# A change to a kernel

A Trainium2 kernel in raw Bass for eight cores. Each change is traced through the code before it is run; then its result is given, and at the end why.

## The inputs

From the reference program:

~~~python
kernel_name = 'mk_prb_d1_jaxref_1024_1c2c69'
def setup_inputs(seed: int = 0):
    np.random.seed(seed)
    _w = jnp.asarray
    def _L0_attn_setup():
        import jax, jax.numpy as jnp
        import numpy as np
        N_HEAD = 16
        key = jax.random.key(seed)
        k1, k2, k3, k4 = jax.random.split(key, 4)
        B, T, C = (2, 2048, 1024)
        x = jax.random.normal(k1, (B, T, C), dtype=jnp.float32)
        W_attn = jax.random.normal(k2, (C, 2 * C), dtype=jnp.float32) * 0.02
        b_attn = jax.random.normal(k3, (2 * C,), dtype=jnp.float32) * 0.02
        head_weights = jax.random.normal(k4, (N_HEAD, C), dtype=jnp.float32) * (1.0 / np.sqrt(C))
        return {'x': x, 'W_attn': W_attn, 'b_attn': b_attn, 'head_weights': head_weights}
    _L0_attn_in = _L0_attn_setup()
    def _L0_ffn_setup():
        import jax, jax.numpy as jnp
        import numpy as np
        B, S, H, E, F = (2, 2048, 1024, 8, 4096)
        key = jax.random.key(seed)
        k1, k2, k3, k4 = jax.random.split(key, 4)
        h = jax.random.normal(k1, (B, S, H), dtype=jnp.float32)
        Wr = jax.random.normal(k2, (H, E), dtype=jnp.float32) / np.sqrt(H)
        W1 = jax.random.normal(k3, (E, H, F), dtype=jnp.float32) / np.sqrt(H)
        W2 = jax.random.normal(k4, (E, F, H), dtype=jnp.float32) / np.sqrt(F)
        return {'h': h, 'Wr': Wr, 'W1': W1, 'W2': W2}
    _L0_ffn_in = _L0_ffn_setup()
    _d = {
        "L0_attn_x": _L0_attn_in["x"],
        "L0_attn_W_attn": _L0_attn_in["W_attn"],
        "L0_attn_b_attn": _L0_attn_in["b_attn"],
        "L0_attn_head_weights": _L0_attn_in["head_weights"],
        "L0_ffn_Wr": _L0_ffn_in["Wr"],
        "L0_ffn_W1": _L0_ffn_in["W1"],
        "L0_ffn_W2": _L0_ffn_in["W2"],
    }
    _x0 = _d["L0_attn_x"]
    _d["L0_attn_x"] = jax.random.normal(jax.random.fold_in(jax.random.key(seed), 1), (4, 4096, 1024), dtype=_x0.dtype)
    del _x0
    return _d
~~~

## The kernel

This version passes the check below. Parts that the changes do not touch are left out, as marked.

~~~python
import contextlib
import numpy as np
import concourse.bass as bass
import concourse.mybir as mybir
from concourse.bass_utils import run_bass_kernel_spmd
F32 = mybir.dt.float32
BF16 = mybir.dt.bfloat16
I32 = mybir.dt.int32
AF = mybir.ActivationFunctionType
ALU = mybir.AluOpType
AX = mybir.AxisListType
P = 128
C = 1024
CG = 8
T_CORE = 2048
NSLOT = 16
HEADS = 16
HS = 64
E = 8
NEG = -1e9
BT = 256
NB = 4096 // BT + 7
NFC = 4
WROWS = E * NFC * P
NSTAGED = 256
BIG = 1.0e6
class Steps:
    def __init__(self, eng, sem):
        self.eng, self.sem, self.n = eng, sem, 0
    def mark(self, ins):
        ins.then_inc(self.sem, 1)
        self.n += 1
    def settle(self):
        self.eng.wait_ge(self.sem, self.n)
CHUNK = 12
def key_chunks(nst):
    out, at = [], 0
    left = -(-nst // CHUNK)
    while left:
        n = nst - at if left == 1 else -(-(nst - at) // (4 * left)) * 4
        out.append((at, n))
        at += n
        left -= 1
    return out
class Unit:
    def __init__(self, j, g0, G, first_of_slot, last_of_slot):
        self.j, self.g0, self.G = j, g0, G
        self.first_of_slot, self.last_of_slot = first_of_slot, last_of_slot
        self.nst = 2 * (j + 1)
        self.chunks = key_chunks(self.nst)
        self.nc = len(self.chunks)
        if self.nc == 1:
            m = max(1, CHUNK // self.nst)
            self.steps = [(i, min(m, G - i), 0) for i in range(0, G, m)]
        else:
            self.steps = [(i, 1, c) for i in range(G) for c in range(self.nc)]
    def col(self, i, c):
        return i * self.nc + c
def attention_units():
    out = []
    for j in range(NSLOT):
        G = 8 if j < 2 else 4 if j < 4 else 2 if j < 8 else 1
        for g0 in range(0, 8, G):
            out.append(Unit(j, g0, G, g0 == 0, g0 + G == 8))
    return out
def build_program():
    nc = bass.Bass("TRN2", target_bir_lowering=False)
    x_seq = nc.dram_tensor("x_seq", [4096, C], F32, kind="ExternalInput").ap()
    w_attn = nc.dram_tensor("w_attn", [C, 2 * C], F32, kind="ExternalInput").ap()
    b_attn = nc.dram_tensor("b_attn", [2 * C], F32, kind="ExternalInput").ap()
    head_w = nc.dram_tensor("head_w", [HEADS, C], F32, kind="ExternalInput").ap()
    wr_in = nc.dram_tensor("wr_in", [C, E], F32, kind="ExternalInput").ap()
    w1_in = nc.dram_tensor("w1_in", [E, C, 4096], F32, kind="ExternalInput").ap()
    w2_in = nc.dram_tensor("w2_in", [E, 4096, C], F32, kind="ExternalInput").ap()
    tri01 = nc.dram_tensor("tri01", [P, P], BF16, kind="ExternalInput").ap()
    iota01 = nc.dram_tensor("iota01", [P, P], BF16, kind="ExternalInput").ap()
    padv = nc.dram_tensor("padv", [P, 1], F32, kind="ExternalInput").ap()
    y_out = nc.dram_tensor("y_out", [T_CORE + BT, C], F32, kind="ExternalOutput").ap()
    q_scr = nc.dram_tensor("q_scratch", [NSLOT * P, C], BF16, kind="Internal").ap()
    hw_b = nc.dram_tensor("hw_bf16", [HEADS, C], BF16, kind="Internal").ap()
    w1_b = nc.dram_tensor("w1_bf16", [WROWS, 8 * C], BF16, kind="Internal").ap()
    w2_b = nc.dram_tensor("w2_bf16", [WROWS, 8 * C], BF16, kind="Internal").ap()
    xp = nc.dram_tensor("xp_scratch", [NB * BT, C], BF16, kind="Internal").ap()
    meta = nc.dram_tensor("meta_scratch", [NB * BT, 2], I32, kind="Internal").ap()
    ga = nc.alloc_sbuf_tensor
    xn_own = ga("xn_own", [P, NSLOT * C], BF16).ap()
    ident = ga("ident", [P, P], BF16).ap()
    iab_i = ga("iab_i", [P, 32], I32).ap()
    msrc = ga("msrc", [P, 64], I32).ap()
    widx = ga("widx", [P, NB * NFC], I32).ap()
    mt = ga("mt", [P, 4 * NB], I32).ap()
    zeros = ga("zeros", [P, C], BF16).ap()
    with contextlib.ExitStack() as attn_stk:
        def big(name, shape, dt):
            return attn_stk.enter_context(nc.sbuf_tensor(name, shape, dt)).ap()
        xn_oth = big("xn_oth", [P, 16 * C], BF16)
        k_fm = big("k_fm", [P, 8 * 4096], BF16)
        mask2 = big("mask2", [P, 2 * P], BF16)
        def xn_tile(pos):
            at = (pos // 2) * C
            return (xn_oth if pos % 2 else xn_own)[:, at:at + C]
        with contextlib.ExitStack() as stk:
            def sb(name, shape, dt):
                return stk.enter_context(nc.sbuf_tensor(name, shape, dt)).ap()
            def ps(name, shape, dt):
                return stk.enter_context(nc.psum_tensor(name, shape, dt)).ap()
            def sem(name):
                return stk.enter_context(nc.semaphore(name))
# ... lines 109 to 126 left out
            k8 = sb("k8", [P, P], F32)
            thr = sb("thr", [P, 64], F32)
            blk_no = sb("blk_no", [P, NB * E], F32)
            row_no = sb("row_no", [P, NB * NFC], F32)
            tri_s = x_st[0][:, 0:P]
            ones_f = x_st[0][:, P:2 * P]
            pre = [x_st[0][:, (2 + r) * P:(3 + r) * P] for r in range(2)]
# ... lines 134 to 136 left out
                                                   for k in range(8)]
            over = x_st[2][:, 0:64]
            later = x_st[2][:, 64:64 + NB * E]
            rows_f = x_st[2][:, 256:256 + NB * NFC]
            m1, m2, gs, grs, wa, wb = [x_st[3][:, 16 * k:16 * k + 16] for k in range(6)]
            iab_f = x_st[3][:, 96:128]
            tot, nblk, start = [x_st[3][:, 128 + E * k:136 + E * k] for k in range(3)]
# ... lines 144 to 171 left out
            with nc.Block() as block:
                @block.sync
                def _(e):
                    for t in range(36):
                        if t >= 4:
                            e.wait_ge(s_xn, t - 3)
                        if t < 32:
                            row = (t // 2 + 16 * (t % 2)) * P
                            e.dma_start(out=x_st[t % 4][:],
                                        in_=x_seq[row:row + P, :]).then_inc(s_x[t % 4], 16)
                        if t >= 4:
                            d = t - 4
                            ib, i = d // 4, d % 4
                            if ib >= 2 and i == 0:
                                e.wait_ge(s_blk, ib - 1)
                            e.dma_start_transpose(
                                out=xnT[ib % 2][:, i * C:(i + 1) * C]
                                .rearrange("q (g t) -> q g t", g=CG),
                                in_=xn_tile(d)).then_inc(s_xt[ib % 2], 16)
                @block.gpsimd
                def _(e):
                    e.memset(eps_t[:], 1e-5).then_inc(s_setup, 1)
                    for half, dest, s_w in ((1, wk_bf, s_wk), (0, wq_bf, s_wq)):
                        for cg in range(CG):
                            e.dma_start(out=dest[:, cg * C:(cg + 1) * C],
                                        in_=w_attn[cg * P:(cg + 1) * P,
                                                   half * C:(half + 1) * C]).then_inc(s_w, 16)
                        if half:
                            e.dma_start(out=tri_bf[:], in_=tri01).then_inc(s_const, 16)
                            e.dma_start(out=padv_sb[:], in_=padv).then_inc(s_const, 16)
                            e.dma_start(out=b_sb[:], in_=b_attn.rearrange("(g p) -> p g", p=P),
                                        allow_slow_non_contiguous=True).then_inc(s_const, 16)
                            e.dma_start(out=wr_bf[:].rearrange("q (g f) -> q g f", g=CG),
                                        in_=wr_in.rearrange("(g p) f -> p g f", p=P)
                                        ).then_inc(s_const, 16)
                    e.memset(ident[:], 0.0).then_inc(s_setup, 1)
                    e.wait_ge(s_setup, 2)
                    e.affine_select(out=ident[:], in_=ident[:], compare_op=ALU.not_equal,
                                    fill=1.0, base=0, pattern=[[-1, P]],
                                    channel_multiplier=1).then_inc(s_setup, 1)
                    e.dma_start(out=hw_b, in_=head_w).then_inc(s_hwb, 16)
                    mv3 = mt[:].rearrange("q (k w) -> q k w", w=2)
                    e.memset(zeros[:], 0.0)
                    e.memset(mt[:], 0).then_inc(s_setup, 1)
                    e.wait_ge(s_setup, 4)
                    e.iota(mv3[:, :, 0:1], [[0, NB], [P, 2], [0, 1]], base=T_CORE,
                           channel_multiplier=1).then_inc(s_setup, 1)
                    e.memset(msrc[:], 0).then_inc(s_setup, 1)
                    e.wait_ge(s_setup, 6)
                    e.dma_start(out=meta.rearrange("(k p) w -> p k w", p=P),
                                in_=mv3).then_inc(s_meta, 16)
                    e.iota(msrc[:].rearrange("q (k w) -> q k w", w=2)[:, :, 0:1],
                           [[P, NSLOT], [0, 2], [0, 1]], base=0,
                           channel_multiplier=1).then_inc(s_rconst, 1)
                    e.iota(k8[:], [[0, NSLOT], [-1, E]], base=E, channel_multiplier=0,
                           allow_small_or_imprecise_dtypes=True)
                    e.iota(thr[:], [[0, E], [BT, 8]], base=0, channel_multiplier=0,
                           allow_small_or_imprecise_dtypes=True)
                    e.iota(blk_no[:], [[1, NB], [0, E]], base=0, channel_multiplier=0,
                           allow_small_or_imprecise_dtypes=True)
                    e.iota(row_no[:], [[0, NB], [P, NFC]], base=0, channel_multiplier=1,
                           allow_small_or_imprecise_dtypes=True)
                    e.wait_ge(s_xn, 32)
                    e.memset(tri_s, 0.0).then_inc(s_rconst, 1)
                    e.wait_ge(s_rconst, 2)
                    e.memset(ones_f, 1.0).then_inc(s_rconst, 1)
                    e.affine_select(out=tri_s, in_=tri_s, compare_op=ALU.is_ge, fill=1.0,
                                    base=0, pattern=[[-1, P]],
                                    channel_multiplier=1).then_inc(s_rconst, 1)
                    e.wait_ge(s_hwb, 16)
                    e.wait_ge(s_meta, 16)
                @block.scalar
                def _(e):
                    def inverse_std(t):
                        e.wait_ge(s_var, t + 1)
                        e.activation(out=lnv[t % 2][:], in_=mv[t % 2][:, 1:2], func=AF.Ln,
                                     bias=eps_t[:]).then_inc(s_ln, 1)
                        e.wait_ge(s_ln, t + 1)
                        e.activation(out=rstd[t % 2][:], in_=lnv[t % 2][:], func=AF.Exp,
                                     scale=-0.5).then_inc(s_rstd, 1)
                    e.wait_ge(s_setup, 1)
                    for t in range(4):
                        inverse_std(t)
                    e.wait_ge(s_bias, 1)
                    for ib in range(8):
                        par = ib % 2
                        for g in range(CG):
                            if g % 2 == 0 and ib < 7:
                                inverse_std(4 * ib + 4 + g // 2)
                            e.wait_ge(s_k, 8 * ib + g + 1)
                            e.activation(out=k_fm[:, g * 4096 + ib * 512: g * 4096 + (ib + 1) * 512],
                                         in_=psK[g % 4][:], func=AF.Identity,
                                         bias=b_sb[:, 8 + g:9 + g]).then_inc(s_kev, 1)
                        if ib >= 2:
                            e.wait_ge(s_qo[par], 32 * (ib // 2))
                        for g in range(CG):
                            e.wait_ge(s_q, 8 * ib + g + 1)
                            e.activation(
                                out=q_st[par][:].rearrange("q (i g t) -> q i g t", i=2, g=CG)
                                [:, :, g, :],
                                in_=psQ[g % 2][:, 0:256].rearrange("q (i t) -> q i t", i=2),
                                func=AF.Identity, bias=bq8[:, g:g + 1],
                                scale=0.125).then_inc(s_qev, 1)
                        e.wait_ge(s_qev, 8 * ib + 8)
                        for i in range(2):
                            j = 2 * ib + i
                            e.dma_start(out=q_scr[j * P:(j + 1) * P, :],
                                        in_=q_st[par][:, i * C:(i + 1) * C]
                                        ).then_inc(s_qo[par], 16)
                    e.wait_ge(s_gz, 1)
                    e.activation(out=ex, in_=zs, func=AF.Exp).then_inc(s_gx, 1)
                    for r in range(2):
                        e.wait_ge(s_qo[r], 128)
                @block.vector
                def _(e):
# ... lines 287 to 313 left out
                    def by_slot(a):
                        return a.rearrange("q (p e) -> q p e", e=E)
                    def spread(a):
                        return a.rearrange("q (p e) -> q p e", e=1).broadcast_to((P, NSLOT, E))
# ... lines 318 to 341 left out
                    first_of(nse, m2)
                    e.tensor_tensor(ind, ind, nse, ALU.add).then_inc(s_sel, 1)
                    e.wait_ge(s_sel, 1)
                    st.mark(e.tensor_scalar(nse, ind, -1.0, -BIG, ALU.add, ALU.mult))
# ... lines 346 to 425 left out
                    st.mark(e.tensor_tensor(same[:, 1:NB], owner[:, 1:NB], owner[:, 0:NB - 1],
                                            ALU.is_equal))
                    st.settle()
                    st.mark(e.tensor_scalar_mul(owner, owner, float(NFC * P)))
                    st.settle()
                    st.mark(e.scalar_tensor_tensor(owner, same, 65536.0, owner, ALU.mult, ALU.add))
                    st.settle()
                    e.tensor_tensor(
                        widx[:].rearrange("q (b f) -> q b f", f=NFC),
                        row_no[:].rearrange("q (b f) -> q b f", f=NFC),
                        owner.rearrange("q (b f) -> q b f", f=1).broadcast_to((P, NB, NFC)),
                        ALU.add)
                @block.tensor
                def _(e):
                    for ib in range(8):
                        xv = xnT[ib % 2][:].rearrange("q (i g t) -> q i g t", i=4, g=CG)
                        e.wait_ge(s_xt[ib % 2], 64 * (ib // 2 + 1))
                        if ib == 0:
                            e.wait_ge(s_wk, 128)
                        for g in range(CG):
                            n = 8 * ib + g
                            if n >= 4:
                                e.wait_ge(s_kev, n - 3)
                            for cg in range(CG):
                                m = e.matmul(psK[g % 4][:],
                                             wk_bf[:, cg * C + g * P: cg * C + (g + 1) * P],
                                             xv[:, :, cg, :],
                                             start=(cg == 0), stop=(cg == CG - 1))
                            m.then_inc(s_k, 1)
                        if ib == 0:
                            e.wait_ge(s_wq, 128)
                            e.wait_ge(s_const, 64)
                        for g in range(CG):
                            n = 8 * ib + g
                            if n >= 2:
                                e.wait_ge(s_qev, n - 1)
                            for cg in range(CG):
                                m = e.matmul(psQ[g % 2][:, 0:256],
                                             wq_bf[:, cg * C + g * P: cg * C + (g + 1) * P],
                                             xv[:, 0:4:2, cg, :],
                                             start=(cg == 0), stop=(cg == CG - 1))
                            m.then_inc(s_q, 1)
                        for i in range(2):
                            j = 2 * ib + i
                            for cg in range(CG):
                                m = e.matmul(psZ[:, j * E:(j + 1) * E], xv[:, 2 * i, cg, :],
                                             wr_bf[:, cg * E:(cg + 1) * E],
                                             start=(cg == 0), stop=(cg == CG - 1))
                        m.then_inc(s_blk, 1)
                    e.wait_ge(s_kev, 64)
                    e.wait_ge(s_sel, 1)
                    e.matmul(psK[0][:, 0:P], tri_s, ind, start=True, stop=True)
                    e.matmul(psK[1][:, 0:P], ones_f, ind, start=True,
                             stop=True).then_inc(s_rank, 1)
        with contextlib.ExitStack() as stk:
            def sb(name, shape, dt):
                return stk.enter_context(nc.sbuf_tensor(name, shape, dt)).ap()
            def ps(name, shape, dt):
                return stk.enter_context(nc.psum_tensor(name, shape, dt)).ap()
            def sem(name):
                return stk.enter_context(nc.semaphore(name))
# ... lines 487 to 493 left out
            probsT = [probsT_r[:, b * 4096:(b + 1) * 4096] for b in range(2)]
            q_slot = [q_r[:, r * C:(r + 1) * C] for r in range(2)]
            hw = [hw_r[:, r * C:(r + 1) * C] for r in range(4)]
            w1 = [k_fm[:, f * 8 * C:(f + 1) * 8 * C] for f in range(NFC)]
            w2 = [probs_r[0][:], probs_r[1][:], probsT_r[:], xn_oth[:, 0:8 * C]]
            xT = [q_r[:].rearrange("q (g t) -> q g t", g=CG),
                  hw_r[:, 0:2 * C].rearrange("q (g t) -> q g t", g=CG)]
# ... lines 501 to 526 left out
            s_xs = sem("b_xn_scattered")
            s_ms = sem("b_meta_scattered")
            s_mt = sem("b_meta_in")
            s_cv = [sem(f"b_weights_cast{r}") for r in range(4)]
            s_zero = sem("b_zero_rows")
            s_w1 = [sem(f"c_w1_in{f}") for f in range(NFC)]
            s_w2 = [sem(f"c_w2_in{f}") for f in range(NFC)]
            s_xT = [sem(f"c_xT_in{r}") for r in range(2)]
            s_hm = sem("c_hidden_mm")
# ... lines 536 to 540 left out
            NU = len(units)
# ... lines 542 to 547 left out
            def steps_at(u, sub):
                if u + 2 >= NU:
                    return []
                n = len(units[u + 2].steps)
                N = 8 * units[u].G
                return [k for k in range(n) if (2 * k + 1) * N // (2 * n) == sub]
            def parts(u):
                G = units[u].G
                for s in range(8 * G):
                    yield s, s // (4 * G), (s // 4) % G, (s // 2) % 2, s % 2
            with nc.Block() as block:
                order = [(u, hd) for u in range(NU) for hd in range(2 * units[u].G)]
                @block.sync
                def _(e):
                    def load_hw(lo, hi):
                        for n in range(lo, hi):
                            u, hd = order[n]
                            un = units[u]
                            h = 2 * (un.g0 + hd % un.G) + hd // un.G
                            if n >= 4:
                                e.wait_ge(s_ev, 2 * (n - 3))
                            e.dma_start(out=hw[n % 4],
                                        in_=hw_b[h:h + 1, :].broadcast_to((P, C))
                                        ).then_inc(s_hw[n % 4], 16)
                    def load_x(j):
                        e.dma_start(out=y_slot[j % 2][:],
                                    in_=x_seq[j * P:(j + 1) * P, :]).then_inc(s_yx[j % 2], 16)
# ... lines 575 to 578 left out
                    for u, un in enumerate(units):
# ... lines 580 to 588 left out
                        for b in range(2):
                            if u:
                                G = units[u - 1].G
# ... lines 592 to 598 left out
                            if u:
                                e.wait_ge(s_pc, pieces_to[u - 1] + 2 * units[u - 1].G * (b + 1))
                            e.dma_start_transpose(
                                out=probsT[b][:, 0:n * P].rearrange("q (n t) -> q n t", t=P),
# ... lines 603 to 607 left out
                        if 4 <= u < 4 + NB:
                            e.dma_start(
                                out=xp[(u - 4) * BT:(u - 3) * BT, :].rearrange(
                                    "(i p) c -> p i c", p=P),
                                in_=zeros[:].rearrange("p (i c) -> p i c", i=1)
                                .broadcast_to((P, 2, C))).then_inc(s_zero, 16)
                    for bk in range(NB):
                        if bk == 0:
                            e.wait_ge(s_xs, 32 * 16)
                            for b in range(2):
                                e.wait_ge(s_s[b], steps_to[NU])
                        elif bk == 1:
                            e.wait_ge(s_ev, pieces_to[NU])
                        else:
                            e.wait_ge(s_hm, 16 * (bk - 1))
                        e.dma_start_transpose(out=xT[bk % 2],
                                              in_=xp[bk * BT:(bk + 1) * BT, :]
                                              ).then_inc(s_xT[bk % 2], 16)
                @block.gpsimd
                def _(e):
                    def stage(k):
                        k -= NSTAGED
                        if k == 0:
                            e.wait_ge(s_zero, 16 * NB)
                        if 0 <= k < 32:
                            e.indirect_dma_start(
                                xp[0:NB * BT, :], bass.IndirectOffsetOnAxis(iab_i[:, k:k + 1], 0),
                                xn_own[:, (k % 16) * C:(k % 16 + 1) * C], None).then_inc(s_xs, 16)
                        elif k >= 32:
                            c = k - 32
                            at = 4 * (c % 16) + 2 * (c // 16)
                            e.indirect_dma_start(
                                meta[0:NB * BT, :], bass.IndirectOffsetOnAxis(iab_i[:, c:c + 1], 0),
                                msrc[:, at:at + 2], None).then_inc(s_ms, 16)
                        else:
                            c = k + NSTAGED
                            if c >= 4:
                                e.wait_ge(s_cv[c % 4], 16 * (c // 4))
                            x, r = c // 32, c % 32
                            if r < 16:
                                g, f = r // 2, 2 * (r % 2)
                                src = w1_in[x, g * P:(g + 1) * P, f * C:(f + 2) * C].rearrange(
                                    "p (f c) -> p f c", f=2)
                                dst = w1_b.rearrange("(x f p) c -> x p f c", x=E, f=NFC)[
                                    x, :, f:f + 2, g * C:(g + 1) * C]
                            else:
                                f, g = (r - 16) // 4, 2 * ((r - 16) % 4)
                                src = w2_in[x, (f * 8 + g) * P:(f * 8 + g + 2) * P, :].rearrange(
                                    "(g p) c -> p g c", p=P)
                                dst = w2_b.rearrange("(x f p) c -> x f p c", x=E, f=NFC)[
                                    x, f, :, g * C:(g + 2) * C].rearrange("p (g c) -> p g c", g=2)
                            e.dma_start(out=dst, in_=src).then_inc(s_cv[c % 4], 16)
                    staged = 0
                    NST = 64 + NSTAGED
                    last_row = e.to_reg(WROWS - 1)
                    def gather(n, which):
                        f = n % NFC
                        table, place, arrived = ((w1_b, w1, s_w1), (w2_b, w2, s_w2))[which]
                        e.indirect_dma_start(
                            place[f], None, table[0:WROWS, :],
                            bass.IndirectOffsetOnAxis(widx[:, n:n + 1], 0),
                            bounds_check=last_row, oob_is_err=False).then_inc(arrived[f], 16)
                    for u, un in enumerate(units):
                        y = y_slot[un.j % 2]
                        for s, b, i, half, part in parts(u):
# ... lines 673 to 680 left out
                            else:
                                e.wait_ge(s_add, n - 1)
                            e.tensor_tensor(dst, dst, y_head[n % 2][:], ALU.add).then_inc(s_add, 1)
                            done = tiles_to[u] + (s // 2 + 1) * un.nst // 2
                            goal = min(NST, NST * max(0, done - 96) // (tiles_to[NU] * 85 // 100))
                            while staged < goal:
                                stage(staged)
                                staged += 1
# ... lines 689 to 694 left out
                            e.dma_start(out=mt[:].rearrange("q (k w) -> q k w", w=2),
                                        in_=meta.rearrange("(k p) w -> p k w", p=P)
                                        ).then_inc(s_mt, 16)
                        if u + 2 < NU and units[u + 2].j == NSLOT - 1 and units[u + 2].g0 % 2:
                            f = units[u + 2].g0 // 2
                            if f == 0:
                                for r in range(4):
                                    e.wait_ge(s_cv[r], NSTAGED // 4 * 16)
                            for b in range(2):
                                e.wait_ge(s_s[b], steps_to[u + 3])
                            gather(f, 0)
                        if u == NU - 2:
                            for f in range(2):
                                for b in range(2):
                                    e.wait_ge(s_tr[b], 16 * (NU - 1 + f))
                                gather(f, 1)
                    e.wait_ge(s_pc, pieces_to[NU])
                    for f in (2, 3):
                        gather(f, 1)
                    for r in range(2):
                        e.wait_ge(s_yo[r], 16 * NSLOT // 2)
                    for n in range(-1, NFC * NB):
                        if n + 1 + NFC < NFC * NB:
                            e.wait_ge(s_hm, 4 * (n + 2))
                            gather(n + 1 + NFC, 0)
                        if n < 0:
                            continue
                        if n + NFC < NFC * NB:
                            e.wait_ge(s_sec, n + 1)
                            gather(n + NFC, 1)
                        if n % NFC == NFC - 1:
                            bk = n // NFC
                            for i in range(2):
                                at = 2 * bk + i
                                e.wait_ge(s_ye, 2 * at + 2)
                                if at:
                                    e.wait_ge(s_sa, 16 * at)
                                e.indirect_dma_start(
                                    y_out[0:T_CORE + BT, :],
                                    bass.IndirectOffsetOnAxis(mt[:, 2 * at:2 * at + 1], 0),
                                    yo[at % 4], None, compute_op=ALU.add).then_inc(s_sa, 16)
                    e.wait_ge(s_sa, 16 * 2 * NB)
                @block.tensor
                def _(e):
# ... lines 739 to 791 left out
                                mm.then_inc(s_pc, 1)
                    def hidden(n):
                        bk, f = n // NFC, n % NFC
                        e.wait_ge(s_w1[f], 16 * (bk + 1))
                        if f == 0:
                            e.wait_ge(s_xT[bk % 2], 16 * (bk // 2 + 1))
                        if n == 0:
                            for b in range(2):
                                e.wait_ge(s_ex[b], steps_to[NU])
                        for fs in range(8):
                            k = fs // 2
                            if n and fs % 2 == 0:
                                e.wait_ge(s_he, 4 * (n - 1) + k + 1)
                            for cg in range(CG):
                                mm = e.matmul(psM[k][:, (fs % 2) * BT:(fs % 2 + 1) * BT],
                                              w1[f][:, cg * C + fs * P: cg * C + (fs + 1) * P],
                                              xT[bk % 2][:, cg, :],
                                              start=(cg == 0), stop=(cg == CG - 1))
                            if fs % 2:
                                mm.then_inc(s_hm, 1)
                    def outputs(n):
                        bk, f = n // NFC, n % NFC
                        e.wait_ge(s_he, 4 * n + 4)
                        e.wait_ge(s_w2[f], 16 * (bk + 1))
                        if n == 0:
                            e.wait_ge(s_ev, pieces_to[NU])
                        elif f == 0:
                            e.wait_ge(s_ye, 4 * bk)
                        for i in range(2):
                            for half in range(2):
                                for fs in range(8):
                                    mm = e.matmul(psF[i][half],
                                                  hid[n % 2][:, fs * BT + i * P: fs * BT + (i + 1) * P],
                                                  w2[f][:, fs * C + half * 512: fs * C + (half + 1) * 512],
                                                  start=(f == 0 and fs == 0),
                                                  stop=(f == NFC - 1 and fs == 7))
                        mm.then_inc(s_sec, 1)
# ... lines 829 to 834 left out
                def _(e):
                    def exps(u, k):
                        un = units[u]
                        i0, m, c = un.steps[k]
                        n = steps_to[u] + k
                        c0, nt = un.chunks[c]
                        for b in range(2):
                            if k == 0 and u >= 2:
                                e.wait_ge(s_tr[b], 16 * (u - 1))
                            e.wait_ge(s_mx[b], n + 1)
                            for i in range(m):
                                col = un.col(i0 + i, c)
                                at = (i0 + i) * un.nst + c0
                                a = e.activation(out=probs[u % 2][b][:, at * P:(at + nt) * P],
                                                 in_=psS[b][:, i * nt * P:(i + 1) * nt * P],
                                                 func=AF.Exp, bias=nM[u % 3][b][:, col:col + 1],
                                                 accum_out=sm[u % 3][b][:, col:col + 1])
                            a.then_inc(s_ex[b], 1)
                        if un.nc > 1 and c == un.nc - 1:
                            lo, hi = un.col(i0, 0), un.col(i0, c)
                            for b in range(2):
                                e.activation(out=fs[u % 3][b][:, lo:hi], in_=nM[u % 3][b][:, lo:hi],
                                             func=AF.Exp, bias=nM[u % 3][b][:, hi:hi + 1],
                                             scale=-1.0).then_inc(s_f[b], 1)
                    for u in range(2):
                        for k in range(len(units[u].steps)):
                            exps(u, k)
                    for u in range(NU):
                        for s in range(8 * units[u].G):
                            for k in steps_at(u, s):
                                exps(u + 2, k)
                    e.wait_ge(s_yo[0], 16 * NSLOT // 2)
                    for n in range(NFC * NB):
                        if n >= 2:
                            e.wait_ge(s_sec, n - 1)
                        for k in range(4):
                            e.wait_ge(s_hm, 4 * n + k + 1)
                            e.activation(out=hid[n % 2][:, k * 512:(k + 1) * 512], in_=psM[k],
                                         func=AF.Relu).then_inc(s_he, 1)
                @block.vector
                def _(e):
                    st = Steps(e, s_step)
                    def maxima(u, k):
# ... lines 878 to 881 left out
                        for b in range(2):
# ... lines 883 to 886 left out
                            if c == 0:
                                e.reduce_max(dst, src, axis=AX.X, negate=True).then_inc(s_mx[b], 1)
                            else:
                                st.mark(e.reduce_max(nmt[b][:], src, axis=AX.X, negate=True))
                                st.settle()
                                e.wait_ge(s_mx[b], n)
                                e.tensor_tensor(dst, nmt[b][:], nM[u % 3][b][:, col - 1:col],
                                                ALU.min).then_inc(s_mx[b], 1)
                    def totals(u, k):
                        un = units[u]
# ... lines 897 to 971 left out
_CACHED = {}
def kernel(L0_attn_x, L0_attn_W_attn, L0_attn_b_attn, L0_attn_head_weights,
# ... lines 974 to 984 left out
    iota = np.tile(np.arange(P, dtype=np.float32), (P, 1)).astype(ml_dtypes.bfloat16)
# ... lines 986 to 1004 left out
        yo = np.asarray(res.results[c]["y_out"], dtype=np.float32)
# ... lines 1006 to 1010 left out
~~~

## The check

Each version is built for the chip and then run in the instruction-level simulator with its race detector on. The run must end, and the outputs must be finite and agree with the reference within bounds. A version can fail by a data race, a semaphore race, a deadlock, NaN or inf, wrong values, a read of memory that it has not written, or a refusal by the build. The simulator fills memory that was never written with NaN and refuses most reads of bytes that still belong to an earlier tile. The race detector takes semaphore waits and drains, with what follows from them, as order. Queue order serves between TensorE's matmuls and transposes, except in the row-tile case below; on another engine it does not order a compute instruction's write after an earlier compute instruction's read, whatever the distance. It also counts as data races, when nothing orders them, two engines on one PSUM bank and 32-partition quadrant, reads included; two matmuls from different row tiles of one tiling mode into one bank and quadrant; and two Pool instructions in which different Q7 cores both read or both write the same 16 partitions, the cores being counted from each operand's start partition. A wait on an engine's compute instruction covers its earlier compute instructions. Most reads of SBUF or PSUM bytes last written under another tensor's name are refused, padding included.

## Change 1, to the kernel above

~~~diff
--- before.py
+++ after.py
@@ -21,8 +21,8 @@
 BT = 256
 NB = 4096 // BT + 7
 NFC = 4
-WROWS = E * NFC * P
-NSTAGED = 256
+WG = 32
+WROWS = E * 2048
 BIG = 1.0e6
 class Steps:
     def __init__(self, eng, sem):
@@ -78,8 +78,6 @@
     y_out = nc.dram_tensor("y_out", [T_CORE + BT, C], F32, kind="ExternalOutput").ap()
     q_scr = nc.dram_tensor("q_scratch", [NSLOT * P, C], BF16, kind="Internal").ap()
     hw_b = nc.dram_tensor("hw_bf16", [HEADS, C], BF16, kind="Internal").ap()
-    w1_b = nc.dram_tensor("w1_bf16", [WROWS, 8 * C], BF16, kind="Internal").ap()
-    w2_b = nc.dram_tensor("w2_bf16", [WROWS, 8 * C], BF16, kind="Internal").ap()
     xp = nc.dram_tensor("xp_scratch", [NB * BT, C], BF16, kind="Internal").ap()
     meta = nc.dram_tensor("meta_scratch", [NB * BT, 2], I32, kind="Internal").ap()
     ga = nc.alloc_sbuf_tensor
@@ -87,9 +85,9 @@
     ident = ga("ident", [P, P], BF16).ap()
     iab_i = ga("iab_i", [P, 32], I32).ap()
     msrc = ga("msrc", [P, 64], I32).ap()
-    widx = ga("widx", [P, NB * NFC], I32).ap()
+    widx = ga("widx", [P, NB * WG], I32).ap()
     mt = ga("mt", [P, 4 * NB], I32).ap()
-    zeros = ga("zeros", [P, C], BF16).ap()
+    zeros = ga("zeros", [P, 512], BF16).ap()
     with contextlib.ExitStack() as attn_stk:
         def big(name, shape, dt):
             return attn_stk.enter_context(nc.sbuf_tensor(name, shape, dt)).ap()
@@ -127,7 +125,6 @@
             k8 = sb("k8", [P, P], F32)
             thr = sb("thr", [P, 64], F32)
             blk_no = sb("blk_no", [P, NB * E], F32)
-            row_no = sb("row_no", [P, NB * NFC], F32)
             tri_s = x_st[0][:, 0:P]
             ones_f = x_st[0][:, P:2 * P]
             pre = [x_st[0][:, (2 + r) * P:(3 + r) * P] for r in range(2)]
@@ -137,7 +134,7 @@
                                                    for k in range(8)]
             over = x_st[2][:, 0:64]
             later = x_st[2][:, 64:64 + NB * E]
-            rows_f = x_st[2][:, 256:256 + NB * NFC]
+            row_no = x_st[2][:, 256:256 + WG]
             m1, m2, gs, grs, wa, wb = [x_st[3][:, 16 * k:16 * k + 16] for k in range(6)]
             iab_f = x_st[3][:, 96:128]
             tot, nblk, start = [x_st[3][:, 128 + E * k:136 + E * k] for k in range(3)]
@@ -229,12 +226,14 @@
                            allow_small_or_imprecise_dtypes=True)
                     e.iota(blk_no[:], [[1, NB], [0, E]], base=0, channel_multiplier=0,
                            allow_small_or_imprecise_dtypes=True)
-                    e.iota(row_no[:], [[0, NB], [P, NFC]], base=0, channel_multiplier=1,
-                           allow_small_or_imprecise_dtypes=True)
                     e.wait_ge(s_xn, 32)
                     e.memset(tri_s, 0.0).then_inc(s_rconst, 1)
                     e.wait_ge(s_rconst, 2)
                     e.memset(ones_f, 1.0).then_inc(s_rconst, 1)
+                    e.iota(row_no[:, 0:16], [[1, 2], [2 * P, CG]], base=0, channel_multiplier=2,
+                           allow_small_or_imprecise_dtypes=True)
+                    e.iota(row_no[:, 16:32], [[P, 16]], base=0, channel_multiplier=1,
+                           allow_small_or_imprecise_dtypes=True)
                     e.affine_select(out=tri_s, in_=tri_s, compare_op=ALU.is_ge, fill=1.0,
                                     base=0, pattern=[[-1, P]],
                                     channel_multiplier=1).then_inc(s_rconst, 1)
@@ -426,14 +425,14 @@
                     st.mark(e.tensor_tensor(same[:, 1:NB], owner[:, 1:NB], owner[:, 0:NB - 1],
                                             ALU.is_equal))
                     st.settle()
-                    st.mark(e.tensor_scalar_mul(owner, owner, float(NFC * P)))
+                    st.mark(e.tensor_scalar_mul(owner, owner, 2048.0))
                     st.settle()
                     st.mark(e.scalar_tensor_tensor(owner, same, 65536.0, owner, ALU.mult, ALU.add))
                     st.settle()
                     e.tensor_tensor(
-                        widx[:].rearrange("q (b f) -> q b f", f=NFC),
-                        row_no[:].rearrange("q (b f) -> q b f", f=NFC),
-                        owner.rearrange("q (b f) -> q b f", f=1).broadcast_to((P, NB, NFC)),
+                        widx[:].rearrange("q (b f) -> q b f", f=WG),
+                        row_no.rearrange("q (b f) -> q b f", b=1).broadcast_to((P, NB, WG)),
+                        owner.rearrange("q (b f) -> q b f", f=1).broadcast_to((P, NB, WG)),
                         ALU.add)
                 @block.tensor
                 def _(e):
@@ -494,7 +493,7 @@
             probsT = [probsT_r[:, b * 4096:(b + 1) * 4096] for b in range(2)]
             q_slot = [q_r[:, r * C:(r + 1) * C] for r in range(2)]
             hw = [hw_r[:, r * C:(r + 1) * C] for r in range(4)]
-            w1 = [k_fm[:, f * 8 * C:(f + 1) * 8 * C] for f in range(NFC)]
+            w1 = [k_fm[:, r * 16 * C:(r + 1) * 16 * C] for r in range(2)]
             w2 = [probs_r[0][:], probs_r[1][:], probsT_r[:], xn_oth[:, 0:8 * C]]
             xT = [q_r[:].rearrange("q (g t) -> q g t", g=CG),
                   hw_r[:, 0:2 * C].rearrange("q (g t) -> q g t", g=CG)]
@@ -527,9 +526,8 @@
             s_xs = sem("b_xn_scattered")
             s_ms = sem("b_meta_scattered")
             s_mt = sem("b_meta_in")
-            s_cv = [sem(f"b_weights_cast{r}") for r in range(4)]
             s_zero = sem("b_zero_rows")
-            s_w1 = [sem(f"c_w1_in{f}") for f in range(NFC)]
+            s_w1 = [sem(f"c_w1_in{r}") for r in range(2)]
             s_w2 = [sem(f"c_w2_in{f}") for f in range(NFC)]
             s_xT = [sem(f"c_xT_in{r}") for r in range(2)]
             s_hm = sem("c_hidden_mm")
@@ -608,9 +606,9 @@
                         if 4 <= u < 4 + NB:
                             e.dma_start(
                                 out=xp[(u - 4) * BT:(u - 3) * BT, :].rearrange(
-                                    "(i p) c -> p i c", p=P),
+                                    "(p i) (h c) -> p (i h) c", p=P, h=2),
                                 in_=zeros[:].rearrange("p (i c) -> p i c", i=1)
-                                .broadcast_to((P, 2, C))).then_inc(s_zero, 16)
+                                .broadcast_to((P, 4, 512))).then_inc(s_zero, 16)
                     for bk in range(NB):
                         if bk == 0:
                             e.wait_ge(s_xs, 32 * 16)
@@ -626,7 +624,6 @@
                 @block.gpsimd
                 def _(e):
                     def stage(k):
-                        k -= NSTAGED
                         if k == 0:
                             e.wait_ge(s_zero, 16 * NB)
                         if 0 <= k < 32:
@@ -639,34 +636,25 @@
                             e.indirect_dma_start(
                                 meta[0:NB * BT, :], bass.IndirectOffsetOnAxis(iab_i[:, c:c + 1], 0),
                                 msrc[:, at:at + 2], None).then_inc(s_ms, 16)
-                        else:
-                            c = k + NSTAGED
-                            if c >= 4:
-                                e.wait_ge(s_cv[c % 4], 16 * (c // 4))
-                            x, r = c // 32, c % 32
-                            if r < 16:
-                                g, f = r // 2, 2 * (r % 2)
-                                src = w1_in[x, g * P:(g + 1) * P, f * C:(f + 2) * C].rearrange(
-                                    "p (f c) -> p f c", f=2)
-                                dst = w1_b.rearrange("(x f p) c -> x p f c", x=E, f=NFC)[
-                                    x, :, f:f + 2, g * C:(g + 1) * C]
-                            else:
-                                f, g = (r - 16) // 4, 2 * ((r - 16) % 4)
-                                src = w2_in[x, (f * 8 + g) * P:(f * 8 + g + 2) * P, :].rearrange(
-                                    "(g p) c -> p g c", p=P)
-                                dst = w2_b.rearrange("(x f p) c -> x f p c", x=E, f=NFC)[
-                                    x, f, :, g * C:(g + 2) * C].rearrange("p (g c) -> p g c", g=2)
-                            e.dma_start(out=dst, in_=src).then_inc(s_cv[c % 4], 16)
                     staged = 0
-                    NST = 64 + NSTAGED
+                    NST = 64
                     last_row = e.to_reg(WROWS - 1)
-                    def gather(n, which):
-                        f = n % NFC
-                        table, place, arrived = ((w1_b, w1, s_w1), (w2_b, w2, s_w2))[which]
-                        e.indirect_dma_start(
-                            place[f], None, table[0:WROWS, :],
-                            bass.IndirectOffsetOnAxis(widx[:, n:n + 1], 0),
-                            bounds_check=last_row, oob_is_err=False).then_inc(arrived[f], 16)
+                    w1_rows = w1_in.rearrange("x c (r f) -> (x c r) f", f=2048)
+                    w2_rows = w2_in.rearrange("x (f i) c -> (x f) (i c)", i=2)
+                    def gather_w1(bk, r):
+                        for g in range(CG):
+                            at = bk * WG + r * CG + g
+                            e.indirect_dma_start(
+                                w1[r][:, g * 2048:(g + 1) * 2048], None, w1_rows[0:WROWS, :],
+                                bass.IndirectOffsetOnAxis(widx[:, at:at + 1], 0),
+                                bounds_check=last_row, oob_is_err=False).then_inc(s_w1[r], 16)
+                    def gather_w2(bk, f):
+                        for k in range(4):
+                            at = bk * WG + 16 + 4 * f + k
+                            e.indirect_dma_start(
+                                w2[f][:, k * 2048:(k + 1) * 2048], None, w2_rows[0:WROWS, :],
+                                bass.IndirectOffsetOnAxis(widx[:, at:at + 1], 0),
+                                bounds_check=last_row, oob_is_err=False).then_inc(s_w2[f], 16)
                     for u, un in enumerate(units):
                         y = y_slot[un.j % 2]
                         for s, b, i, half, part in parts(u):
@@ -695,33 +683,29 @@
                             e.dma_start(out=mt[:].rearrange("q (k w) -> q k w", w=2),
                                         in_=meta.rearrange("(k p) w -> p k w", p=P)
                                         ).then_inc(s_mt, 16)
-                        if u + 2 < NU and units[u + 2].j == NSLOT - 1 and units[u + 2].g0 % 2:
-                            f = units[u + 2].g0 // 2
-                            if f == 0:
-                                for r in range(4):
-                                    e.wait_ge(s_cv[r], NSTAGED // 4 * 16)
+                        if u + 2 < NU and units[u + 2].j == NSLOT - 1 and units[u + 2].g0 % 4 == 3:
                             for b in range(2):
                                 e.wait_ge(s_s[b], steps_to[u + 3])
-                            gather(f, 0)
+                            gather_w1(0, units[u + 2].g0 // 4)
                         if u == NU - 2:
                             for f in range(2):
                                 for b in range(2):
                                     e.wait_ge(s_tr[b], 16 * (NU - 1 + f))
-                                gather(f, 1)
+                                gather_w2(0, f)
                     e.wait_ge(s_pc, pieces_to[NU])
                     for f in (2, 3):
-                        gather(f, 1)
+                        gather_w2(0, f)
                     for r in range(2):
                         e.wait_ge(s_yo[r], 16 * NSLOT // 2)
                     for n in range(-1, NFC * NB):
-                        if n + 1 + NFC < NFC * NB:
+                        if n % 2 == 0 and n + 1 + NFC < NFC * NB:
                             e.wait_ge(s_hm, 4 * (n + 2))
-                            gather(n + 1 + NFC, 0)
+                            gather_w1((n + 1 + NFC) // NFC, (n + 1) % NFC // 2)
                         if n < 0:
                             continue
                         if n + NFC < NFC * NB:
                             e.wait_ge(s_sec, n + 1)
-                            gather(n + NFC, 1)
+                            gather_w2(n // NFC + 1, n % NFC)
                         if n % NFC == NFC - 1:
                             bk = n // NFC
                             for i in range(2):
@@ -792,7 +776,8 @@
                                 mm.then_inc(s_pc, 1)
                     def hidden(n):
                         bk, f = n // NFC, n % NFC
-                        e.wait_ge(s_w1[f], 16 * (bk + 1))
+                        if f % 2 == 0:
+                            e.wait_ge(s_w1[f // 2], 128 * (bk + 1))
                         if f == 0:
                             e.wait_ge(s_xT[bk % 2], 16 * (bk // 2 + 1))
                         if n == 0:
@@ -803,8 +788,9 @@
                             if n and fs % 2 == 0:
                                 e.wait_ge(s_he, 4 * (n - 1) + k + 1)
                             for cg in range(CG):
+                                at = cg * 2048 + (f % 2) * C + k * 2 * P + fs % 2
                                 mm = e.matmul(psM[k][:, (fs % 2) * BT:(fs % 2 + 1) * BT],
-                                              w1[f][:, cg * C + fs * P: cg * C + (fs + 1) * P],
+                                              w1[f // 2][:, at:at + 2 * P - 1:2],
                                               xT[bk % 2][:, cg, :],
                                               start=(cg == 0), stop=(cg == CG - 1))
                             if fs % 2:
@@ -812,7 +798,7 @@
                     def outputs(n):
                         bk, f = n // NFC, n % NFC
                         e.wait_ge(s_he, 4 * n + 4)
-                        e.wait_ge(s_w2[f], 16 * (bk + 1))
+                        e.wait_ge(s_w2[f], 64 * (bk + 1))
                         if n == 0:
                             e.wait_ge(s_ev, pieces_to[NU])
                         elif f == 0:
~~~

### Trace

1. The hunks, in order.
 - Constants: `WG = 32`, `WROWS = E * 2048 = 16384`; `NSTAGED` goes.
 - DRAM `w1_b` and `w2_b` go.
 - `widx` grows from 92 to 736 I32 columns; `zeros` shrinks from 1024 to 512 bf16 columns.
 - `row_no` stops being a tensor and becomes `x_st[2][:, 256:288]`; `rows_f` goes.
 - Pool iotas for `row_no` move behind `e.wait_ge(s_xn, 32)` and are now two.
 - The owner scale becomes 2048; the `widx` sum broadcasts `row_no` over blocks.
 - `w1` becomes two places of 16·C columns; `s_cv` goes; `s_w1` has two semaphores.
 - The zero DMA writes `xp` in another order.
 - `stage` loses the weight casts, and `NST` becomes 64.
 - `gather` becomes `gather_w1` (8 DMAs) and `gather_w2` (4 DMAs), straight from the f32 inputs.
 - Gather issue points, the `hidden` and `outputs` waits, and the `w1` slice change.

2. Are the `w1` rows right? `"x c (r f) -> (x c r) f"` gives row 2048x + 2c + r. The iota `[[1, 2], [2 * P, CG]]` with multiplier 2 gives r + 256g + 2p in column 8r + g, which is 2(128g + p) + r. `at = bk * WG + r * CG + g` picks that column. The rows match.

3. Is the hidden permutation consistent with `w2`? `hidden` reads columns (f%2)·1024 + 256k + fs%2 + 2m, for m from 0 to 127; `at:at + 2 * P - 1:2` ends at at+254, so 128 columns. Partition m of block fs thus holds unit 1024f + 256k + 2m + fs%2. A `w2` row is (4f+k)·128 + p and holds units 1024f + 256k + 2p + i, at column 2048k + 1024i, which is block fs = 2k + i. The two orders agree.

4. Bounds: owner 7 reaches at most 7·2048 + 2047 = 16383, equal to `last_row`. A repeated owner adds 65536 and is skipped, so the old weights stay in the same place. An owner of 8, if one occurs, starts at 16384 and is also skipped. All values are exact in fp32.

5. Is f32 to bf16 in these DMAs legal? They are issued on `gpsimd`, and the Trainium skill's DMA page ties a cast during DMA to the software generator there. Legal.

6. `row_no` in `x_st[2]`: `later` ends at 64 + 184 = 248, below 256. The iotas follow `s_xn` 32, so normalisation has finished with the buffer. Does the vector engine wait for them? They stand before the `affine_select` that raises `s_rconst` to 4. TensorE reads `tri_s` after waiting only on `s_kev` and `s_sel`, so the vector engine must have that increment behind it before `s_sel`. The wait itself is in left-out lines, but that covers the earlier iotas.

7. Space: `widx` adds 2576 bytes, `zeros` gives back 1024 and `row_no` 368 in the first phase. The net growth is 1184 bytes there, 1552 in the second. Left-out allocations prevent a total.

8. Weight waits: `gather_w1` adds 8·16 = 128 per place and block, matching `128 * (bk + 1)`; `gather_w2` adds 64, matching `64 * (bk + 1)`. In the block loop, n = 0 waits `s_hm` 8, so hidden 0 and 1 have read `w1[0]`, then fetches block 1 half 0. n = 2 waits 16 and fetches half 1. n = 88 would give 93, beyond 92, and stops; n = 86 fetches block 22 half 1. Before the blocks, `g0 % 4 == 3` fetches halves 0 and 1 after the scores of g0 3 and 7, when the matching half of `k_fm` is finished with.

9. The zero DMA: rows 2p + i, halves h; i steps 1024 and h steps 512, so `(i h)` is one step of 512 with count 4. The source broadcasts to the same shape. All 256 rows are covered.

10. Staging order is next. `stage(0)` now reaches `e.wait_ge(s_zero, 16 * NB)`, which is 368, at its very first call. Before, k = 0 came only after 256 weight casts. When does the first call come? Units: slots 0 and 1 give u = 0 and 1, slots 2 and 3 two units each (u = 2 to 5), slots 4 to 7 four each (u = 6 to 21), slots 8 to 15 eight each, so NU = 86.
 The line `done = tiles_to[u] + (s // 2 + 1) * un.nst // 2` advances 2·G·nst per unit, hence 32(j+1) per slot. That takes `tiles_to[NU]` as 32·136 = 4352, and 85 percent as 3699. The definition is in left-out lines; this sum is the one consistent with the increment.

11. Running `goal` with `NST = 64`:
 - u = 2 starts at 96 and ends at 144: 64·48 // 3699 = 0.
 - u = 3 has nst = 6, G = 4, starts at 144; at s = 7, done = 144 + 4·3 = 156, and 64·60 // 3699 = 1.

 So Pool calls `stage(0)` in unit 3. In the old code `stage` reached k = 0 at goal 257, near done = 3067, in slot 13, around u = 62.

12. Who raises `s_zero` to 368? Only sync, `if 4 <= u < 4 + NB`, one 16 per unit for u = 4 to 26. Pool in unit 3 therefore waits for sync to pass unit 26. Can sync run 23 units ahead of Pool? Before each transpose sync does `e.wait_ge(s_pc, pieces_to[u - 1] + 2 * units[u - 1].G * (b + 1))`, so unit 25's context matmuls must be done by then.

13. Do those matmuls depend on Pool? Pool is the reader of `y_head[n % 2]`, in `e.tensor_tensor(dst, dst, y_head[n % 2][:], ALU.add).then_inc(s_add, 1)`. GpSimd cannot read PSUM, so another engine fills the two `y_head` buffers, and each refill needs Pool's add from two pieces before. With Pool blocked, at most about two more pieces are evicted. The evicting lines and TensorE's wait for its PSUM are left out, but the PSUM outputs are finite and must await eviction.
 Sync itself also needs `e.wait_ge(s_ev, 2 * (n - 3))` for `hw` loads, and `y_slot[j % 2]` has two buffers, so slot 8's x rows cannot load over a slot Pool has not finished.

14. The cycle closes: Pool (unit 3) waits for `s_zero` 368; sync needs evictions through unit 25; evictions need `s_add` from Pool, whose queue is stopped at the wait. The Trainium skill's PSUM page gives GpSimdE's queue as strict FIFO, so no later add overtakes it. Timing does not matter, since no zero DMA for units far beyond 3 can be issued first.

15. Weighing: addressing, permutation, bounds, cast and weight semaphores close. What remains is a possible refusal for space, which cannot be totalled, and a circular wait that holds on every schedule. The forecast is that the run stops in attention, around unit 3, with Pool on `s_zero`, and the version fails as a deadlock.

Verdict before the run: it deadlocks (chance of passing: 4 in 100).

### Result

The version deadlocked.

~~~text
DeadlockException: Deadlock detected!
simulate(): machine quiescent with 5 timeline(s) still parked — deadlock:
  Core 0: SP waits for DVE, DVE waits for PL, PL waits for SP.
  Core 0: SP is stuck at I-2408 (EventSemaphore, just before kernel.py:567): b_product_weighted (Sem150) is 86 and must be >= 88. DVE I-29632 (TensorScalarPtr, kernel.py:935) would add 1, but comes 2 instructions after I-29630, where DVE is stuck; 425 more instructions would add to it.
  Core 0: DVE is stuck at I-29630 (EventSemaphore, just before kernel.py:935): b_y_added (Sem151) is 84 and must be >= 85. PL I-3852 (TensorTensor, kernel.py:671) would add 1, but comes 5 instructions after I-3847, where PL is stuck; 427 more instructions would add to it.
  Core 0: PL is stuck at I-3847 (EventSemaphore, just before kernel.py:630): b_zero_rows (Sem159) is 0 and must be >= 368. SP I-2426 (DMACopy, kernel.py:607) would add 16, but comes 18 instructions after I-2408, where SP is stuck; 22 more instructions would add to it.
  Core 0: PE is stuck at I-6952 (EventSemaphore, just before kernel.py:772): b_product_weighted (Sem150) is 86 and must be >= 87. DVE I-29632 (TensorScalarPtr, kernel.py:935) would add 1, but comes 2 instructions after I-29630, where DVE is stuck; 425 more instructions would add to it.
  Core 0: ACT is stuck at I-27174 (EventSemaphore, just before kernel.py:834): b_max0 (Sem138) is 15 and must be >= 16. DVE I-29647 (TensorReduce, kernel.py:874) would add 1, but comes 17 instructions after I-29630, where DVE is stuck; 209 more instructions would add to it.
~~~

## Trying a fix

Steps 10 to 14 found this. `PL` is the wait in `stage(0)`: `b_zero_rows` 0 of 368. `b_y_added` 84 of 85 holds `DVE`; `b_product_weighted` 86 of 88 holds `SP`, whose zero DMA is 18 instructions on. The repair has to start staging after unit 26's zero DMA can issue.

~~~diff
--- before.py
+++ after.py
@@ -671,5 +671,6 @@
                             e.tensor_tensor(dst, dst, y_head[n % 2][:], ALU.add).then_inc(s_add, 1)
                             done = tiles_to[u] + (s // 2 + 1) * un.nst // 2
-                            goal = min(NST, NST * max(0, done - 96) // (tiles_to[NU] * 85 // 100))
+                            goal = min(NST, 5 * NST * max(0, done - 96)
+                                       // (tiles_to[NU] * 85 // 100) - 4 * NST)
                             while staged < goal:
                                 stage(staged)
~~~

With 5·64 = 320 and 256 taken off, `goal` is negative until done is about 3067, in slot 13. Unit 26's zero DMA then needs from Pool only adds and `y_out` stores that Pool has already issued. All 64 scatters finish near 3795, exactly where the passing kernel put them, so the later `mt` load meets the same order. Space has passed the build. The remaining risk lies in what the deadlock hid: the converting gathers and the strided weights, which the trace found consistent. Chance of passing: 85 in 100.

The patched version passed the check.

The run confirms that the later start of staging ends the deadlock and that nothing behind it fails the check; the patched version was not run on a chip. The patch cures the fault by the passing kernel's thresholds and keeps the change whole. It gives up only an earlier start of the scatters. Issuing sync's zero DMAs earlier, in place of `if 4 <= u < 4 + NB`, might be another place to mend; that was not run, and whether it clears the cycle rests on left-out lines of sync's loop. One sentence before the run needs correcting: `goal` is negative only while `done` is below 3056, and it is 0 from there to 3066, which stages nothing either.

## Why change 1 failed

The deciding rule comes from the code and the message: an in-order Pool queue must not wait for a count whose producers wait on later work of that queue. In the passing kernel 256 weight casts stood ahead of k = 0, so the pace of `goal` held the wait on `s_zero` back until sync was well past its zero DMAs. A chip would hang likewise (not run), since the PSUM page gives GpSimdE's queue as strict FIFO.

The trace in hindsight. Steps 10 to 14 decided it, and the message confirms the cycle. Recounted: the adds up to s = 7 of unit 3, 32 + 32 + 16 + 4, are the 84 of `b_y_added`, which agrees with the stop before unit 4's zero DMA, as the 0 in `b_zero_rows` shows.

Step 11's "around u = 62" is loose, since `done` first reaches 3067 in u = 64, still in slot 13. Step 10 rested on `tiles_to` and step 13 on the evicting lines, both left out; the message settles the second, with the vector engine waiting for `b_y_added`. Step 6's wait for `s_rconst` and step 7's space stay unprinted; the patched version, which keeps both, passed, so the doubts close for the checker.

To carry over. When work is removed from the front of a paced queue, recompute when the next item's blocking wait is first reached, and check that its producer can get there without that queue's later instructions.
